# A change to a kernel

A Trainium2 kernel in raw Bass. Each change is traced through the code before it is run; then its result is given, and at the end why.

## The inputs

From the reference program:

~~~python
kernel_name = 'mk_xattn_ffn_d1_seqx_r4_a66b46'
~~~

The reference program's inputs, by name, type and shape:

~~~text
x: float32 [2, 1024, 256]
ctx_1024: float32 [2, 154, 256]
L0_xattn_proj_q: float32 [16, 256, 64]
L0_xattn_bias_q: float32 [1, 16, 1, 64]
L0_xattn_proj_k: float32 [16, 256, 64]
L0_xattn_bias_k: float32 [1, 16, 1, 64]
L0_xattn_proj_v: float32 [16, 256, 64]
L0_xattn_bias_v: float32 [1, 16, 1, 64]
L0_xattn_w_out: float32 [256, 1024]
L0_ffn_w_gate: float32 [704, 256]
L0_ffn_w_up: float32 [704, 256]
L0_ffn_w_down: float32 [256, 704]
~~~

## The kernel

This version passes the check below. Parts that the changes do not touch are left out, as marked.

~~~python
from contextlib import ExitStack
import numpy as np
import concourse.bass as bass
from concourse import mybir
ALU = mybir.AluOpType
ACT = mybir.ActivationFunctionType
AX = mybir.AxisListType
F32 = mybir.dt.float32
F16 = mybir.dt.float16
I32 = mybir.dt.int32
P = 128
B, N, D = 2, 1024, 256
L = 154
H, DK = 16, 64
F = 704
BLOCK = 16
EPS = 1e-5
NEWTON = 4
LN_STEPS = 9 + 3 * NEWTON
KC = D // P
STEPS = N // P
PAIRS = H // 2
PW = 2 * L
QUADS = PAIRS // 2
QW = 2 * PW
SC = H * L
CHUNKS = -(-SC // P)
SCP = CHUNKS * P
GROUPS = CHUNKS // 4
W1 = 2 * F
W1T = W1 // P
GU = F // 2
# ... lines 33 to 45 stand in the diff
def shift(i, s, d):
    return i + (s + d) // 2, (s + d) % 2
def exists(i):
    return not isinstance(i, int) or 0 <= i < STEPS
# ... lines 50 to 55 stand in the diff
    with eng.Fori(first, last) as i:
        body(i)
    for i in range(last, STEPS):
        body(i)
def xattn_ffn_kernel(nc, x, ctx_in, proj_q, bias_q, proj_k, bias_k, proj_v, bias_v, w_out,
                     w_gate, w_up, w_down, out):
    with ExitStack() as ctx:
        def sb(name, shape, dt):
            return ctx.enter_context(nc.sbuf_tensor(name, shape, dt))
        def sem(name):
            return ctx.enter_context(nc.semaphore(name))
        xs = sb("xs", [P, B, STEPS, D], F32)
# ... lines 68 to 74 left out
        wffn = sb("wffn", [P, WALL], F32)
        ident = sb("ident", [P, P], F32)
        biasT = sb("biasT", [P, 3 * PAIRS], F32)
        stats = sb("stats", [P, B * STEPS, 6], F32)
        ln = sb("ln", [P, 10, B * STEPS], F32)
        MEAN, RSTD = 8, 9
        xn = sb("xn", [P, B, D], F32)
        xnT_h = sb("xnT_h", [P, KC, B * P], F16)
        xnT_l = sb("xnT_l", [P, KC, B * P], F16)
        negmax = sb("negmax", [P, 2, H], F32)
# ... lines 85 to 90 stand in the diff
        raw = {n: arena[:, j * RAW:(j + 1) * RAW] for j, n in enumerate("qkvo")}
        arena16 = arena[:, 4 * RAW:6 * RAW].bitcast(F16)
        wk_h, wk_l, wv_h, wv_l = (arena16[:, j * RAW:(j + 1) * RAW].rearrange("p (c n) -> p c n", c=KC)
                                  for j in range(4))
        q_h, q_l = (raw["q"].bitcast(F16)[:, j * RAW:(j + 1) * RAW]
                    .rearrange("p (a t) -> p a t", a=PAIRS) for j in range(2))
        prob = arena[:, RAW:RAW + 2 * SCP].rearrange("p (s n) -> p s n", s=2)
# ... lines 98 to 101 left out
        wtmp = [arena[:, QT0 + j * WSLICE:QT0 + (j + 1) * WSLICE] for j in range(2)]
        wtmp.append(sb("wtmp2", [P, WSLICE], F32)[:, :])
        arena2 = sb("arena2", [P, 4 * B * SCP], F16)
        vbd_h, vbd_l = (arena2[:, j * 2 * B * SCP:(j + 1) * 2 * B * SCP]
# ... lines 106 to 108 left out
        def take(n):
            cursor[0] += n
            assert cursor[0] <= 2 * B * SCP
# ... lines 112 to 132 stand in the diff
        ident_zero, ident_ready = sem("ident_zero"), sem("ident_ready")
        kbd_zero, vbd_zero, pad_zero = sem("kbd_zero"), sem("vbd_zero"), sem("pad_zero")
        bias_ready = sem("bias_ready")
        w_high, w_low = sem("w_high"), sem("w_low")
        job_mm, job_high, job_low = sem("job_mm"), sem("job_high"), sem("job_low")
        stats_done, ln_step = sem("stats_done"), sem("ln_step")
        xn_ready, xt_mm, xt_high, xt_low = sem("xn_ready"), sem("xt_mm"), sem("xt_high"), sem("xt_low")
        q_mm, q_high, q_low = sem("q_mm"), sem("q_high"), sem("q_low")
        scored, max_done, ebias_ready = sem("scored"), sem("max_done"), sem("ebias_ready")
        exp_done, rinv_ready, normed = sem("exp_done"), sem("rinv_ready"), sem("normed")
        pt_mm, pt_high, pt_low = sem("pt_mm"), sem("pt_high"), sem("pt_low")
        mixed, x1_ready = sem("mixed"), sem("x1_ready")
# ... lines 145 to 158 stand in the diff
        J_K = J_CTX + KC
        J_WO = J_K + PAIRS
        J_V = J_WO + PAIRS // 2
        J_VW = J_V + PAIRS
# ... lines 163 to 174 stand in the diff
        wd_tiles = wffn[:, W1T * D:WALL].rearrange("p (r f) -> p r f", r=KC)
        block = ctx.enter_context(nc.Block())
        @block.sync
        def _(sp):
            sp.dma_start(ctx_rows, ctx_in.rearrange("b (s p) d -> p (b s) d", p=L // 2)).then_inc(ld_ctx, 16)
            for j, bias in enumerate((bias_q, bias_k, bias_v)):
                sp.dma_start(bias_rows[j * PAIRS:(j + 1) * PAIRS, :],
                             bias.rearrange("o (a u) z k -> (o a) (u z k)", u=2)).then_inc(ld_bias, 16)
# ... lines 183 to 189 left out
            for b in range(B):
                sp.dma_start(xs[:, b], x[b].rearrange("(i p) d -> p i d", p=P)).then_inc(ld_x, 16)
            load_proj("q", proj_q, ld_q)
            full, rest = F // P, F % P
            sp.dma_start(w_tiles[:, 0:full], w_gate[0:full * P, :].rearrange("(j p) d -> p j d", p=P)).then_inc(ld_ffn, 16)
            sp.dma_start(w_tiles[0:rest, full], w_gate[full * P:F, :]).then_inc(ld_ffn, 16)
            sp.dma_start(w_tiles[rest:P, full], w_up[0:P - rest, :]).then_inc(ld_ffn, 16)
            sp.dma_start(w_tiles[:, full + 1:], w_up[P - rest:F, :].rearrange("(j p) d -> p j d", p=P)).then_inc(ld_ffn, 16)
            sp.dma_start(wd_tiles, w_down.rearrange("(r p) f -> p r f", p=P)).then_inc(ld_ffn, 16)
            def store(i):
                for s in range(B):
                    wait(sp, y_ready, 2 * i + s + 1)
                    sp.dma_start(out[s, bass.ds(i * P, P), :], y[:, s, :]).then_inc(stored[s], 16)
# ... lines 203 to 207 left out
        def _(pe):
# ... lines 209 to 270 left out
            def query(i, j):
                if j == 0:
                    pe.wait_ge(xt_low, i + 1)
                else:
                    pe.wait_ge(q_low, QUADS * i + j)
# ... lines 276 to 281 left out
            def score(i, s, j):
                n = QUADS * (2 * i + s) + j
                if s == 0:
                    pe.wait_ge(q_low, QUADS * i + j + 1)
                wait(pe, exp_done, n - 1)
# ... lines 287 to 291 left out
            def turn_p(i, s, g):
                pe.wait_ge(normed, QUADS * (2 * i + s) + last_quad(g) + 1)
                wait(pe, pt_low, GROUPS * (2 * i + s) + g - 1)
# ... lines 295 to 298 left out
            def mix(i, s, g):
                if g == 0:
                    wait(pe, x1_ready, 2 * i + s)
                pe.wait_ge(pt_low, GROUPS * (2 * i + s) + g + 1)
                for k in range(4):
                    c = 4 * g + k
# ... lines 305 to 310 stand in the diff
                    ni, ns = shift(i, s, 1)
                    for g in range(GROUPS):
                        if g < QUADS and exists(ni): score(ni, ns, g)
                        turn_p(i, s, g)
# ... lines 315 to 320 stand in the diff
                            mix(*shift(i, s, -1), GROUPS - 1)
            pe.wait_ge(w_low, 3)
            turn_x(0)
            for j in range(QUADS):
                query(0, j)
            pe.wait_ge(job_low, J_END)
# ... lines 327 to 351 stand in the diff
                last.then_inc(xqt_mm, 1)
            def gate_up(i, s):
                t = 2 * i + s
                pe.wait_ge(xqt_low, t + 1)
                wait(pe, hid_ready, t)
                for m in range(4):
                    for c in range(KC):
                        last = three(ps[:, m, 0:GU], xnT_h[:, c, 0:P], xnT_l[:, c, 0:P],
                                     w1_h[:, c, m * GU:(m + 1) * GU], w1_l[:, c, m * GU:(m + 1) * GU],
                                     c == 0, c == KC - 1)
                last.then_inc(gu_mm, 1)
            def turn_h(i, s):
                t = 2 * i + s
                pe.wait_ge(hq_done, t + 1)
# ... lines 366 to 395 stand in the diff
                act.wait_ge(ld, 16)
                v = raw[name].rearrange("p (h c k) -> p c h k", c=KC, k=DK)
                for c in range(KC):
                    last = act.activation(high[:, c].rearrange("p (h k) -> p h k", h=H), v[:, c], ACT.Copy, scale=WS)
                last.then_inc(w_high, 1)
            split_proj("k", wk_h, ld_k)
            for c in range(KC):
                act.wait_ge(job_mm, J_CTX + c + 1)
                act.activation(cT_h[:, c], bank(J_CTX + c)[:, 0:B * L], ACT.Copy).then_inc(job_high, 1)
            act.wait_ge(bias_ready, 1)
            act.wait_ge(kbd_zero, 1)
            def heads_out(n, dst_h, col, bcol):
                act.wait_ge(job_mm, n + 1)
# ... lines 409 to 416 left out
            for j in range(PAIRS // 2):
                act.wait_ge(job_mm, J_WO + j + 1)
                act.activation(wot_h[:, 2 * j:2 * j + 2].rearrange("p a d -> p (a d)"), bank(J_WO + j),
                               ACT.Copy, scale=WS).then_inc(job_high, 1)
# ... lines 421 to 425 left out
            for n in range(J_VW, J_END):
                c = 2 * ((n - J_VW) % (CHUNKS // 2))
                act.wait_ge(job_mm, n + 1)
                act.activation(vw[:, (n - J_VW) // (CHUNKS // 2), c:c + 2, 0:D],
                               bank(n).rearrange("p (k d) -> p k d", k=2), ACT.Copy, scale=VWS).then_inc(job_high, 1)
            def x_high(i):
                act.wait_ge(xt_mm, i + 1)
                act.activation(xnT_h[:, :, :].rearrange("p c t -> p (c t)"), ps[:, Q_BANK, :], ACT.Copy).then_inc(xt_high, 1)
            def q_high_part(i, j):
                act.wait_ge(q_mm, QUADS * i + j + 1)
                for k in range(2):
                    last = act.activation(q_h[:, 2 * j + k], ps[:, Q_BANK, k * 256:(k + 1) * 256], ACT.Identity,
                                          bias=biasT[:, 2 * j + k:2 * j + k + 1])
                last.then_inc(q_high, 1)
            def exps(i, s, j):
                act.wait_ge(ebias_ready, QUADS * (2 * i + s) + j + 1)
                for k in range(4):
                    h = 4 * j + k
                    last = act.activation(prob[:, s, h * L:(h + 1) * L],
                                          ps[:, 2 * (j % 2) + k // 2, (k % 2) * L:(k % 2 + 1) * L],
                                          ACT.Exp, bias=ebias[:, s, h:h + 1], scale=LOGIT,
                                          accum_out=rsum[:, s, h:h + 1])
                last.then_inc(exp_done, 1)
            def p_high(i, s, g):
                t = 2 * i + s
# ... lines 451 to 456 stand in the diff
                    ni, ns = shift(i, s, 1)
# ... lines 458 to 463 stand in the diff
            x_high(0)
            for j in range(QUADS):
                q_high_part(0, j)
            act.wait_ge(pad_zero, 1)
# ... lines 468 to 489 stand in the diff
                               scale=1.0 / FS).then_inc(silu_done, 1)
            def h_high(i, s):
# ... lines 492 to 508 stand in the diff
                dve.wait_ge(ld, 16)
                dve.wait_ge(w_high, n)
                v = raw[name].rearrange("p (h c k) -> p c h k", c=KC, k=DK)
                for c in range(KC):
                    last = dve.scalar_tensor_tensor(low[:, c].rearrange("p (h k) -> p h k", h=H), v[:, c], WS,
# ... lines 514 to 516 left out
            dve.wait_ge(job_mm, J_BIAS + 1)
            dve.tensor_scalar(biasT[:, :], bank(J_BIAS)[:, 0:3 * PAIRS], WS, None, ALU.mult).then_inc(bias_ready, 1)
            dve.wait_ge(bias_ready, 1)
            dve.tensor_scalar(ln[:, 7, 0:1], biasT[:, 0:1], 1.0, None, ALU.mult).then_inc(job_low, 1)
            for c in range(KC):
                dve.wait_ge(job_high, c + 1)
                dve.tensor_tensor(cT_l[:, c], bank(J_CTX + c)[:, 0:B * L], cT_h[:, c], ALU.subtract).then_inc(job_low, 1)
            split_proj("k", wk_h, wk_l, ld_k, 1)
            dve.wait_ge(kbd_zero, 2)
            def heads_out(n, dst_h, dst_l, col, bcol):
                dve.wait_ge(job_high, n)
                for u in range(2):
                    r = slice(u * DK, (u + 1) * DK)
                    cols = slice(col + u * L, col + (u + 1) * L)
                    last = dve.scalar_tensor_tensor(dst_l[r, :, cols],
# ... lines 532 to 549 left out
            def layernorm(t0, t1, base):
                st = stats[:, :, :].rearrange("p (b t) k -> p k b t", b=B)[:, :, :, t0:t1]
                r = [ln[:, j].rearrange("p (b t) -> p b t", b=B)[:, :, t0:t1] for j in range(10)]
                step = [base]
                def done(ins, last=True):
                    ins.then_inc(ln_step, 1)
                    step[0] += 1
                    if last:
                        dve.wait_ge(ln_step, step[0])
                done(dve.tensor_tensor(r[0], st[:, 1], st[:, 4], ALU.add), False)
                done(dve.tensor_tensor(r[1], st[:, 1], st[:, 4], ALU.subtract), False)
                done(dve.tensor_tensor(r[2], st[:, 2], st[:, 5], ALU.add))
                done(dve.tensor_scalar(r[MEAN], r[0], 0.5, None, ALU.mult), False)
                done(dve.scalar_tensor_tensor(r[3], r[1], 0.25, r[1], ALU.mult, ALU.mult), False)
                done(dve.tensor_scalar(r[4], r[2], 1.0 / D, EPS, ALU.mult, ALU.add))
                done(dve.tensor_tensor(r[5], r[4], r[3], ALU.add))
                done(dve.tensor_scalar(r[6].bitcast(I32), r[5].bitcast(I32), 1, None, ALU.logical_shift_right))
                done(dve.tensor_scalar(r[RSTD].bitcast(I32), r[6].bitcast(I32), -1.0, float(0x5F375A00), ALU.mult, ALU.add))
                for _ in range(NEWTON):
                    done(dve.scalar_tensor_tensor(r[6], r[RSTD], -0.5, r[RSTD], ALU.mult, ALU.mult))
                    done(dve.tensor_tensor(r[7], r[6], r[5], ALU.mult))
                    done(dve.scalar_tensor_tensor(r[RSTD], r[7], 1.5, r[RSTD], ALU.add, ALU.mult))
                assert step[0] == base + LN_STEPS
# ... lines 573 to 590 left out
            def x_low(i):
                dve.wait_ge(xt_high, i + 1)
                dve.tensor_tensor(xnT_l[:, :, :].rearrange("p c t -> p (c t)"), ps[:, Q_BANK, :],
                                  xnT_h[:, :, :].rearrange("p c t -> p (c t)"), ALU.subtract).then_inc(xt_low, 1)
            def q_low_part(i, j):
                dve.wait_ge(q_high, QUADS * i + j + 1)
                for k in range(2):
                    last = dve.scalar_tensor_tensor(q_l[:, 2 * j + k], ps[:, Q_BANK, k * 256:(k + 1) * 256],
# ... lines 599 to 601 left out
            def row_max(i, s, j):
# ... lines 603 to 608 left out
                dve.tensor_scalar(ebias[:, s, 4 * j:4 * j + 4], negmax[:, s, 4 * j:4 * j + 4], LOGIT, None,
                                  ALU.mult).then_inc(ebias_ready, 1)
            def inverse(i, s, j):
                dve.wait_ge(exp_done, QUADS * (2 * i + s) + j + 1)
                dve.reciprocal(rinv[:, s, 4 * j:4 * j + 4], rsum[:, s, 4 * j:4 * j + 4]).then_inc(rinv_ready, 1)
            def p_low(i, s, g):
                dve.wait_ge(pt_high, GROUPS * (2 * i + s) + g + 1)
                dve.tensor_tensor(pT[:, 1, g, :], ps[:, T_BANK + (s + g) % 2, :], pT[:, 0, g, :],
                                  ALU.subtract).then_inc(pt_low, 1)
            def add_attention(i, s):
                t = 2 * i + s + 1
                xv = xs[:, s, bass.ds(i, 1), :].rearrange("p o d -> p (o d)")
                dve.wait_ge(mixed, GROUPS * t)
# ... lines 622 to 643 stand in the diff
                    ni, ns = shift(i, s, 1)
                    for g in range(GROUPS):
                        if s == 0 and g == 0 and exists(n): normalise_x(n)
                        if g == 1 and exists(shift(i, s, -1)[0]): add_attention(*shift(i, s, -1))
                        if g < QUADS and exists(ni): row_max(ni, ns, g)
                        if g > 0 and exists(ni): inverse(ni, ns, g - 1)
# ... lines 650 to 664 stand in the diff
            x_low(0)
            for j in range(QUADS):
                q_low_part(0, j)
            for j in range(QUADS):
# ... lines 669 to 747 stand in the diff
                               pattern=[[-1, P]], channel_multiplier=1).then_inc(ident_ready, 1)
            for t in (kbd_h, kbd_l):
                pool.memset(t[:, :, :, :].rearrange("p b a n -> p (b a n)").bitcast(F32), 0.0).then_inc(kbd_zero, 1)
            for j in range(2):
                pool.memset(arena2[:, j * 2 * B * SCP:(j + 1) * 2 * B * SCP].bitcast(F32), 0.0).then_inc(vbd_zero, 1)
            pool.wait_ge(job_mm, J_VW)
            pool.memset(prob[:, :, SC:SCP], 0.0).then_inc(pad_zero, 1)
            def norm(i, s, j):
                pool.wait_ge(rinv_ready, QUADS * (2 * i + s) + j + 1)
# ... lines 757 to 809 stand in the diff
    import numpy as _np
    import concourse.bacc as _bacc
    from concourse import mybir as _mybir
# ... lines 813 to 823 left out
~~~

## The check

Each version is built for the chip and then run in the instruction-level simulator with its race detector on. The run must end, and the outputs must be finite and agree with the reference within bounds. A version can fail by a data race, a semaphore race, a deadlock, NaN or inf, wrong values, a read of memory that it has not written, or a refusal by the build. The simulator fills memory that was never written with NaN and refuses most reads of bytes that still belong to an earlier tile. The race detector takes semaphore waits and drains, with what follows from them, as order. Queue order serves between TensorE's matmuls and transposes, except in the row-tile case below; on another engine it does not order a compute instruction's write after an earlier compute instruction's read, whatever the distance. It also counts as data races, when nothing orders them, two engines on one PSUM bank and 32-partition quadrant, reads included; two matmuls from different row tiles of one tiling mode into one bank and quadrant; and two Pool instructions in which different Q7 cores both read or both write the same 16 partitions, the cores being counted from each operand's start partition. A wait on an engine's compute instruction covers its earlier compute instructions. Most reads of SBUF or PSUM bytes last written under another tensor's name are refused, padding included.

## Change 1, to the kernel above

~~~diff
--- before.py
+++ after.py
@@ -33,13 +33,15 @@
 FC = -(-F // P)
 FP_ = FC * P
 WALL = W1T * D + KC * F
-WSLICE = WALL // STEPS
+W_STEPS = 6
+WSLICE = WALL // W_STEPS
 WS = 16.0
 VWS = 1.0 / 16.0
 VW_SCALE = WS * WS * VWS
 LOGIT = 1.0 / (WS * WS * DK ** 0.5)
 FS = 32.0
 HS = 16.0
+LAG = 3
 MAGIC = 1.5 * 2.0 ** 22
 SIXTH = float(np.float32(1) / np.float32(6))
 BELOW = 1.0 - 2.0 ** -24
@@ -50,6 +52,8 @@
 def wait(eng, sem, value):
     if not isinstance(value, int) or value > 0:
         eng.wait_ge(sem, value)
+def step_of(t):
+    return t // 2, t % 2
 def steps(eng, body, first=1, last=STEPS - 1):
     for i in range(first):
         body(i)
@@ -85,6 +89,7 @@
         ebias = sb("ebias", [P, 2, H], F32)
         rsum = sb("rsum", [P, 2, H], F32)
         rinv = sb("rinv", [P, 2, H], F32)
+        minus_magic = sb("minus_magic", [P, 1], F32)
         bias_rows = sb("bias_rows", [3 * PAIRS, P], F32)
         RAW = H * KC * DK
         arena = sb("arena", [P, 6 * RAW], F32)
@@ -112,21 +117,30 @@
             return a2[:, cursor[0] - n:cursor[0]]
         w1_h, w1_l = (take(KC * W1 // 2).bitcast(F16).rearrange("p (c n) -> p c n", c=KC) for _ in range(2))
         wdT = take(FC * D).bitcast(F16).rearrange("p (c n) -> p c n", c=FC)
-        hq = take(FP_)
+        hq = take(2 * FP_).rearrange("p (s n) -> p s n", s=2)
         hT_h, hT_l = (take(FP_ // 2).bitcast(F16) for _ in range(2))
         silu = take(F)
-        hid = arena[:, RAW + 3 * F + 3 * D:RAW + 5 * F + 3 * D].rearrange("p (s n) -> p s n", s=2)
-        h_v, h_e, h_m = (arena[:, RAW + j * F:RAW + (j + 1) * F] for j in range(3))
+        mark = [RAW]
+        def over(n):
+            mark[0] += n
+            assert mark[0] <= 6 * RAW
+            return arena[:, mark[0] - n:mark[0]]
+        x_tmp = tuple(over(2 * D) for _ in range(3))
+        assert mark[0] <= RAW + SCP
+        hid = over(2 * F).rearrange("p (s n) -> p s n", s=2)
+        h_tmp = [tuple(over(F) for _ in range(3)) for _ in range(2)]
         y = take(2 * D).rearrange("p (s n) -> p s n", s=2)
         xq = take(2 * D).rearrange("p (s n) -> p s n", s=2)
-        blk = sb("blk", [P, 3, 2, 3, F // BLOCK], F32)
+        xnorm = take(2 * D).rearrange("p (s n) -> p s n", s=2)
+        blk_w = sb("blk_w", [P, 3, F // BLOCK], F32)
+        blk_h = sb("blk_h", [P, 2, 3, F // BLOCK], F32)
+        blk_x = sb("blk_x", [P, 4, 2 * D // BLOCK], F32)
         vw16 = vw[:, B - 1].rearrange("p c n -> p (c n)")
         cT_h, cT_l = (vw16[:, j * KC * B * L:(j + 1) * KC * B * L].rearrange("p (c n) -> p c n", c=KC) for j in range(2))
         ctx_rows = vw16[0:L // 2, 2 * KC * B * L:2 * KC * B * L + 4 * B * D].bitcast(F32).rearrange("p (j d) -> p j d", j=2 * B)
-        x_tmp = tuple(arena[:, RAW + 3 * F + j * D:RAW + 3 * F + (j + 1) * D] for j in range(3))
         ps = ctx.enter_context(nc.psum_tensor("ps", [P, 8, 512], F32))
         T_BANK, O_BANK, Q_BANK = 4, 6, 7
-        HT_BANK, XT_BANK, D_BANK = 4, 6, 7
+        HT_BANK, D_BANK, XT_BANK = 4, 6, 7
         RING = 6
         ld_ctx, ld_k, ld_v, ld_o = sem("ld_ctx"), sem("ld_k"), sem("ld_v"), sem("ld_o")
         ld_x, ld_q, ld_ffn, ld_bias = sem("ld_x"), sem("ld_q"), sem("ld_ffn"), sem("ld_bias")
@@ -145,14 +159,14 @@
         wscaled, wvalued, wgrid = sem("wscaled"), sem("wvalued"), sem("wgrid")
         wq_round, wq_done = sem("wq_round"), sem("wq_done")
         wt_mm, wt_high, wt_low, pad2_zero = sem("wt_mm"), sem("wt_high"), sem("wt_low"), sem("pad2_zero")
-        xnorm, xscaled, xvalued, xgrid = sem("xnorm"), sem("xscaled"), sem("xvalued"), sem("xgrid")
-        xq_round, xq_done = sem("xq_round"), sem("xq_done")
+        xnormed, xscaled, xvalued, xpower = sem("xnormed"), sem("xscaled"), sem("xvalued"), sem("xpower")
+        xmagic, xgrid, xq_round, xq_done = sem("xmagic"), sem("xgrid"), sem("xq_round"), sem("xq_done")
         xqt_mm, xqt_high, xqt_low = sem("xqt_mm"), sem("xqt_high"), sem("xqt_low")
         gu_mm, silu_done, hid_ready = sem("gu_mm"), sem("silu_done"), sem("hid_ready")
-        hscaled, hvalued, hgrid = sem("hscaled"), sem("hvalued"), sem("hgrid")
-        hq_round, hq_done = sem("hq_round"), sem("hq_done")
+        hscaled, hvalued, hpower = sem("hscaled"), sem("hvalued"), sem("hpower")
+        hmagic, hgrid, hq_round, hq_done = sem("hmagic"), sem("hgrid"), sem("hq_round"), sem("hq_done")
         ht_mm, ht_high, ht_low = sem("ht_mm"), sem("ht_high"), sem("ht_low")
-        down_mm, y_ready = sem("down_mm"), sem("y_ready")
+        down_mm, y_copied, y_ready = sem("down_mm"), sem("y_copied"), sem("y_ready")
         stored = [sem("stored0"), sem("stored1")]
         J_BIAS = 0
         J_CTX = 1
@@ -163,12 +177,18 @@
         J_END = J_VW + B * CHUNKS // 2
         WT_JOBS = [("w1", c, j) for c in range(KC) for j in range(0, W1T, 4)] + \
                   [("wd", 0, j) for j in range(0, FC, 2)]
+        def jobs_of(g):
+            return range(2 * g, min(2 * g + 2, len(WT_JOBS)))
         def bank(n):
             return ps[:, n % RING, :]
         def pairs_of(c):
             return [p for p in range(PAIRS) if PW * p < P * (c + 1) and PW * (p + 1) > P * c]
-        def spread(k, s, r, n):
-            return blk[:, k, s, r, 0:n // BLOCK].unsqueeze(2).to_broadcast([P, n // BLOCK, BLOCK])
+        def spread(v):
+            return v.unsqueeze(2).to_broadcast([P, v.shape[1], BLOCK])
+        def blocks(v):
+            return v.rearrange("p (b e) -> p b e", e=BLOCK)
+        def both(v):
+            return v.rearrange("p s n -> p (s n)")
         def last_quad(g):
             return min(QUADS - 1, (512 * g + 511) // QW)
         w_tiles = wffn[:, 0:W1T * D].rearrange("p (j d) -> p j d", j=W1T)
@@ -305,6 +325,24 @@
                     last = three(ps[:, O_BANK, 0:D], pT[:, 0, g, k * P:(k + 1) * P], pT[:, 1, g, k * P:(k + 1) * P],
                                  vw[:, s, c, 0:D], vw[:, s, c, D:2 * D], c == 0, c == CHUNKS - 1)
                 last.then_inc(mixed, 1)
+            def turn_weights(g):
+                if g == 0:
+                    pe.wait_ge(wq_done, W_STEPS)
+                    pe.wait_ge(exp_done, 2 * STEPS * QUADS)
+                for n in jobs_of(g):
+                    kind, c, j0 = WT_JOBS[n]
+                    wait(pe, wt_low, n - 3)
+                    o = ps[:, n % 4, :]
+                    if kind == "w1":
+                        for k in range(min(4, W1T - j0)):
+                            last = pe.transpose(o[:, k * P:(k + 1) * P], w_tiles[:, j0 + k, c * P:(c + 1) * P], ident[:, :])
+                    else:
+                        for k in range(2):
+                            m = min(P, F - (j0 + k) * P)
+                            for r in range(KC):
+                                last = pe.transpose(o[0:m, k * D + r * P:k * D + (r + 1) * P],
+                                                    wd_tiles[:, r, (j0 + k) * P:(j0 + k) * P + m], ident[:, :])
+                    last.then_inc(wt_mm, 1)
             def attention(i):
                 n = i + 1
                 for s in range(B):
@@ -315,6 +353,7 @@
                         if s == 0 and g == 1 and exists(n): turn_x(n)
                         if s == 0 and g >= 2 and exists(n): query(n, g - 2)
                         if s == 1 and g == 1 and exists(n): query(n, QUADS - 1)
+                        if not exists(ni): turn_weights(g)
                         if g > 0:
                             mix(i, s, g - 1)
                         elif exists(shift(i, s, -1)[0]):
@@ -327,25 +366,9 @@
             for j in range(QUADS):
                 score(0, 0, j)
             steps(pe, attention)
-            mix(STEPS - 1, 1, GROUPS - 1)
-            pe.wait_ge(wq_done, STEPS)
-            pe.wait_ge(x1_ready, 2 * STEPS)
-            for n, (kind, c, j0) in enumerate(WT_JOBS):
-                wait(pe, wt_low, n - 3)
-                o = ps[:, n % 4, :]
-                if kind == "w1":
-                    for k in range(min(4, W1T - j0)):
-                        last = pe.transpose(o[:, k * P:(k + 1) * P], w_tiles[:, j0 + k, c * P:(c + 1) * P], ident[:, :])
-                else:
-                    for k in range(2):
-                        m = min(P, F - (j0 + k) * P)
-                        for r in range(KC):
-                            last = pe.transpose(o[0:m, k * D + r * P:k * D + (r + 1) * P],
-                                                wd_tiles[:, r, (j0 + k) * P:(j0 + k) * P + m], ident[:, :])
-                last.then_inc(wt_mm, 1)
             def turn_xq(i, s):
                 t = 2 * i + s
-                pe.wait_ge(xq_done, t + 1)
+                pe.wait_ge(xq_done, i + 1)
                 wait(pe, xqt_low, t)
                 for c in range(KC):
                     last = pe.transpose(ps[:, XT_BANK, c * P:(c + 1) * P], xq[:, s, c * P:(c + 1) * P], ident[:, :])
@@ -366,30 +389,31 @@
                 wait(pe, ht_low, t)
                 for c in range(FC):
                     last = pe.transpose(ps[:, HT_BANK + c // 4, (c % 4) * P:(c % 4 + 1) * P],
-                                        hq[:, c * P:(c + 1) * P], ident[:, :])
+                                        hq[:, s, c * P:(c + 1) * P], ident[:, :])
                 last.then_inc(ht_mm, 1)
             def down(i, s):
                 t = 2 * i + s
                 pe.wait_ge(ht_low, t + 1)
-                wait(pe, y_ready, t)
+                wait(pe, y_copied, t)
                 for c in range(FC):
                     last = three(ps[:, D_BANK, 0:D], hT_h[:, c * P:(c + 1) * P], hT_l[:, c * P:(c + 1) * P],
                                  wdT[:, c, 0:D], wdT[:, c, D:2 * D], c == 0, c == FC - 1)
                 last.then_inc(down_mm, 1)
             def ffn(i):
                 for s in range(B):
-                    before = shift(i, s, -2)
-                    after = shift(i, s, 1)
+                    before, after = shift(i, s, -LAG), shift(i, s, 1)
                     gate_up(i, s)
                     if exists(before[0]): turn_h(*before)
                     if exists(after[0]): turn_xq(*after)
                     if exists(before[0]): down(*before)
+            turn_xq(0, 0)
+            mix(STEPS - 1, 1, GROUPS - 1)
             pe.wait_ge(wt_low, len(WT_JOBS))
-            turn_xq(0, 0)
+            pe.wait_ge(x1_ready, 2 * STEPS)
             steps(pe, ffn, first=2)
-            for s in range(B):
-                turn_h(STEPS - 1, s)
-                down(STEPS - 1, s)
+            for t in range(2 * STEPS - LAG, 2 * STEPS):
+                turn_h(*step_of(t))
+                down(*step_of(t))
         @block.scalar
         def _(act):
             def split_proj(name, high, ld):
@@ -451,6 +475,35 @@
                 act.wait_ge(pt_mm, GROUPS * t + g + 1)
                 wait(act, mixed, GROUPS * (t - 1) + g + 1)
                 act.activation(pT[:, 0, g, :], ps[:, T_BANK + (s + g) % 2, :], ACT.Copy).then_inc(pt_high, 1)
+            def weights_high(g):
+                if g == 0:
+                    act.wait_ge(pad2_zero, 1)
+                for n in jobs_of(g):
+                    kind, c, j0 = WT_JOBS[n]
+                    act.wait_ge(wt_mm, n + 1)
+                    o = ps[:, n % 4, :]
+                    if kind == "w1":
+                        w = min(4, W1T - j0) * P
+                        last = act.activation(w1_h[:, c, j0 * P:j0 * P + w], o[:, 0:w], ACT.Copy, scale=FS)
+                    else:
+                        for k in range(2):
+                            m = min(P, F - (j0 + k) * P)
+                            last = act.activation(wdT[0:m, j0 + k, 0:D], o[0:m, k * D:(k + 1) * D], ACT.Copy, scale=FS)
+                    last.then_inc(wt_high, 1)
+            def magic(tmp, power, done, t):
+                _, e, m = tmp
+                act.wait_ge(power, t + 1)
+                act.activation(m, e, ACT.Relu, scale=MAGIC, bias=minus_magic[:, 0:1]).then_inc(done, 1)
+                act.wait_ge(done, 2 * t + 1)
+                act.activation(m, m, ACT.Copy, bias=MAGIC).then_inc(done, 1)
+            def magic_x(i):
+                magic(x_tmp, xpower, xmagic, i)
+            def magic_h(i, s):
+                magic(h_tmp[s], hpower, hmagic, 2 * i + s)
+            def xq_high(i, s):
+                act.wait_ge(xqt_mm, 2 * i + s + 1)
+                act.activation(xnT_h[:, :, 0:P], ps[:, XT_BANK, 0:D].rearrange("p (c t) -> p c t", c=KC),
+                               ACT.Copy).then_inc(xqt_high, 1)
             def attention(i):
                 n = i + 1
                 for s in range(B):
@@ -458,6 +511,9 @@
                     for g in range(GROUPS):
                         if g > 0 and exists(ni): exps(ni, ns, g - 1)
                         p_high(i, s, g)
+                        if not exists(ni):
+                            weights_high(g)
+                            if g in (1, 3): magic_x(g // 2)
                         if s == 0 and g == 1 and exists(n): x_high(n)
                         if s == 0 and g >= 2 and exists(n): q_high_part(n, g - 2)
                         if s == 1 and g == 1 and exists(n): q_high_part(n, QUADS - 1)
@@ -468,22 +524,6 @@
             for j in range(QUADS):
                 exps(0, 0, j)
             steps(act, attention)
-            act.wait_ge(pad2_zero, 1)
-            for n, (kind, c, j0) in enumerate(WT_JOBS):
-                act.wait_ge(wt_mm, n + 1)
-                o = ps[:, n % 4, :]
-                if kind == "w1":
-                    w = min(4, W1T - j0) * P
-                    act.activation(w1_h[:, c, j0 * P:j0 * P + w], o[:, 0:w], ACT.Copy, scale=FS).then_inc(wt_high, 1)
-                else:
-                    for k in range(2):
-                        m = min(P, F - (j0 + k) * P)
-                        last = act.activation(wdT[0:m, j0 + k, 0:D], o[0:m, k * D:(k + 1) * D], ACT.Copy, scale=FS)
-                    last.then_inc(wt_high, 1)
-            def xq_high(i, s):
-                act.wait_ge(xqt_mm, 2 * i + s + 1)
-                act.activation(xnT_h[:, :, 0:P], ps[:, XT_BANK, 0:D].rearrange("p (c t) -> p c t", c=KC),
-                               ACT.Copy).then_inc(xqt_high, 1)
             def silu_gate(i, s):
                 act.wait_ge(gu_mm, 2 * i + s + 1)
                 act.activation(silu.rearrange("p (m n) -> p m n", m=2), ps[:, 0:2, 0:GU], ACT.Silu,
@@ -492,17 +532,24 @@
                 act.wait_ge(ht_mm, 2 * i + s + 1)
                 act.activation(hT_h, ps[:, HT_BANK:HT_BANK + 2, :].rearrange("p a n -> p (a n)")[:, 0:FP_],
                                ACT.Copy, scale=HS).then_inc(ht_high, 1)
+            def y_copy(i, s):
+                act.wait_ge(down_mm, 2 * i + s + 1)
+                wait(act, stored[s], 16 * i)
+                act.activation(y[:, s], ps[:, D_BANK, 0:D], ACT.Copy, scale=1.0 / (HS * FS)).then_inc(y_copied, 1)
             def ffn(i):
                 for s in range(B):
-                    before = shift(i, s, -2)
-                    after = shift(i, s, 1)
+                    before, after = shift(i, s, -LAG), shift(i, s, 1)
                     silu_gate(i, s)
                     if exists(before[0]): h_high(*before)
                     if exists(after[0]): xq_high(*after)
+                    if exists(before[0]): y_copy(*before)
+                    if s == 1 and exists(i + 2): magic_x(i + 2)
+                    magic_h(i, s)
             xq_high(0, 0)
-            steps(act, ffn)
-            for s in range(B):
-                h_high(STEPS - 1, s)
+            steps(act, ffn, first=3, last=STEPS - 2)
+            for t in range(2 * STEPS - LAG, 2 * STEPS):
+                h_high(*step_of(t))
+                y_copy(*step_of(t))
         @block.vector
         def _(dve):
             def split_proj(name, high, low, ld, n):
@@ -622,22 +669,65 @@
                 dve.scalar_tensor_tensor(xv, ps[:, O_BANK, 0:D], 1.0 / VW_SCALE, xv, ALU.mult, ALU.add).then_inc(x1_ready, 1)
                 dve.wait_ge(x1_ready, t)
                 row_stats(s, i).then_inc(stats_done, 1)
-            def block_scales(src, n, k, s, done, t):
-                amax, scale, inv = (blk[:, k, s, r, 0:n // BLOCK] for r in range(3))
-                dve.tensor_reduce(amax, src.rearrange("p (b e) -> p b e", e=BLOCK), AX.X, ALU.max,
-                                  apply_absolute_value=True).then_inc(done, 1)
+            def block_scales(src, r, done, t):
+                amax, scale, inv = r
+                dve.tensor_reduce(amax, blocks(src), AX.X, ALU.max, apply_absolute_value=True).then_inc(done, 1)
                 dve.wait_ge(done, 3 * t + 1)
                 dve.tensor_scalar(scale, amax, SIXTH, 1e-12, ALU.mult, ALU.max).then_inc(done, 1)
                 dve.wait_ge(done, 3 * t + 2)
                 dve.reciprocal(inv, scale).then_inc(done, 1)
-            def to_grid(tmp, valued, done, t):
-                v, e, m = tmp
+            def power(tmp, valued, done, t):
+                v, e, _ = tmp
                 dve.wait_ge(valued, t + 1)
                 dve.tensor_scalar(e.bitcast(I32), v.bitcast(I32), 0x7F800000, None, ALU.bitwise_and).then_inc(done, 1)
-                dve.wait_ge(done, 3 * t + 1)
-                dve.tensor_scalar(m, e, 1.0, MAGIC, ALU.max, ALU.mult).then_inc(done, 1)
-                dve.wait_ge(done, 3 * t + 2)
+            def grid(tmp, magic_done, done, t):
+                v, e, m = tmp
+                dve.wait_ge(magic_done, 2 * t + 2)
                 dve.scalar_tensor_tensor(e, v, BELOW, m, ALU.mult, ALU.add).then_inc(done, 1)
+            def weights_to_grid(i):
+                v, e, m = wtmp
+                dve.wait_ge(wscaled, 3 * i + 3)
+                dve.tensor_tensor(blocks(v), blocks(wffn[:, bass.ds(i * WSLICE, WSLICE)]), spread(blk_w[:, 2]),
+                                  ALU.mult).then_inc(wvalued, 1)
+                dve.wait_ge(wvalued, i + 1)
+                dve.tensor_scalar(e.bitcast(I32), v.bitcast(I32), 0x7F800000, None, ALU.bitwise_and).then_inc(wgrid, 1)
+                dve.wait_ge(wgrid, 3 * i + 1)
+                dve.tensor_scalar(m, e, 1.0, MAGIC, ALU.max, ALU.mult).then_inc(wgrid, 1)
+                dve.wait_ge(wgrid, 3 * i + 2)
+                dve.scalar_tensor_tensor(e, v, BELOW, m, ALU.mult, ALU.add).then_inc(wgrid, 1)
+            def weights_low(g):
+                for n in jobs_of(g):
+                    kind, c, j0 = WT_JOBS[n]
+                    dve.wait_ge(wt_high, n + 1)
+                    o = ps[:, n % 4, :]
+                    if kind == "w1":
+                        w = min(4, W1T - j0) * P
+                        last = dve.scalar_tensor_tensor(w1_l[:, c, j0 * P:j0 * P + w], o[:, 0:w], FS,
+                                                        w1_h[:, c, j0 * P:j0 * P + w], ALU.mult, ALU.subtract)
+                    else:
+                        for k in range(2):
+                            m = min(P, F - (j0 + k) * P)
+                            last = dve.scalar_tensor_tensor(wdT[0:m, j0 + k, D:2 * D], o[0:m, k * D:(k + 1) * D], FS,
+                                                            wdT[0:m, j0 + k, 0:D], ALU.mult, ALU.subtract)
+                    last.then_inc(wt_low, 1)
+            def scales_x(i):
+                for s in range(B):
+                    last = dve.tensor_scalar(xnorm[:, s], xs[:, s, bass.ds(i, 1), :].rearrange("p o d -> p (o d)"),
+                                             ln[:, MEAN, bass.ds(s * STEPS + i, 1)], ln[:, RSTD, bass.ds(s * STEPS + i, 1)],
+                                             ALU.subtract, ALU.mult)
+                last.then_inc(xnormed, 1)
+                dve.wait_ge(xnormed, i + 1)
+                block_scales(both(xnorm), [blk_x[:, r] for r in range(3)], xscaled, i)
+            def power_x(i):
+                wait(dve, xq_done, i)
+                power(x_tmp, xvalued, xpower, i)
+            def grid_x(i):
+                grid(x_tmp, xmagic, xgrid, i)
+                dve.tensor_scalar(blk_x[:, 3], blk_x[:, 1], 1.0, None, ALU.mult).then_inc(xgrid, 1)
+            def xq_low(i, s):
+                dve.wait_ge(xqt_high, 2 * i + s + 1)
+                dve.tensor_tensor(xnT_l[:, :, 0:P], ps[:, XT_BANK, 0:D].rearrange("p (c t) -> p c t", c=KC),
+                                  xnT_h[:, :, 0:P], ALU.subtract).then_inc(xqt_low, 1)
             def attention(i):
                 n = i + 1
                 for s in range(B):
@@ -650,15 +740,19 @@
                         p_low(i, s, g)
                         if s == 0 and g == 1 and exists(n): x_low(n)
                         if s == 0 and g >= 2 and exists(n): q_low_part(n, g - 2)
-                        if s == 1 and g == 0:
-                            block_scales(wffn[:, bass.ds(i * WSLICE, WSLICE)], WSLICE, 0, 0, wscaled, i)
+                        w = s == 1 and not (isinstance(i, int) and i >= W_STEPS)
+                        if w and g == 0:
+                            block_scales(wffn[:, bass.ds(i * WSLICE, WSLICE)], [blk_w[:, r] for r in range(3)], wscaled, i)
                         if s == 1 and g == 1 and exists(n): q_low_part(n, QUADS - 1)
-                        if s == 1 and g == 3:
-                            w = wffn[:, bass.ds(i * WSLICE, WSLICE)].rearrange("p (b e) -> p b e", e=BLOCK)
-                            dve.wait_ge(wscaled, 3 * i + 3)
-                            dve.tensor_tensor(wtmp[0].rearrange("p (b e) -> p b e", e=BLOCK), w,
-                                              spread(0, 0, 2, WSLICE), ALU.mult).then_inc(wvalued, 1)
-                            to_grid(wtmp, wvalued, wgrid, i)
+                        if w and g == 3: weights_to_grid(i)
+                        if not exists(n) and s == 0 and g == 2:
+                            dve.wait_ge(stats_done, 4 * STEPS - 2)
+                            layernorm(0, STEPS - 1, LN_STEPS)
+                        if not exists(ni):
+                            if g in (0, 2): scales_x(g // 2)
+                            weights_low(g)
+                            if g in (1, 3): power_x(g // 2)
+                            if g == 2: grid_x(0)
             for n in range(J_VW, J_END):
                 vw_low(n)
             normalise_x(0)
@@ -669,79 +763,49 @@
                 row_max(0, 0, j)
                 inverse(0, 0, j)
             dve.wait_ge(ld_ffn, 80)
-            steps(dve, attention)
+            steps(dve, attention, last=W_STEPS)
+            xq_low(0, 0)
             add_attention(STEPS - 1, 1)
             dve.wait_ge(stats_done, 4 * STEPS)
-            layernorm(0, STEPS, LN_STEPS)
-            for n, (kind, c, j0) in enumerate(WT_JOBS):
-                dve.wait_ge(wt_high, n + 1)
-                o = ps[:, n % 4, :]
-                if kind == "w1":
-                    w = min(4, W1T - j0) * P
-                    dve.scalar_tensor_tensor(w1_l[:, c, j0 * P:j0 * P + w], o[:, 0:w], FS, w1_h[:, c, j0 * P:j0 * P + w],
-                                             ALU.mult, ALU.subtract).then_inc(wt_low, 1)
-                else:
-                    for k in range(2):
-                        m = min(P, F - (j0 + k) * P)
-                        last = dve.scalar_tensor_tensor(wdT[0:m, j0 + k, D:2 * D], o[0:m, k * D:(k + 1) * D], FS,
-                                                        wdT[0:m, j0 + k, 0:D], ALU.mult, ALU.subtract)
-                    last.then_inc(wt_low, 1)
-            def scales_x(i, s):
-                t = 2 * i + s
-                wait(dve, xqt_mm, t - 1)
-                dve.tensor_scalar(xq[:, s], xs[:, s, bass.ds(i, 1), :].rearrange("p o d -> p (o d)"),
-                                  ln[:, MEAN, bass.ds(s * STEPS + i, 1)], ln[:, RSTD, bass.ds(s * STEPS + i, 1)],
-                                  ALU.subtract, ALU.mult).then_inc(xnorm, 1)
-                dve.wait_ge(xnorm, t + 1)
-                block_scales(xq[:, s], D, 1, s, xscaled, t)
-            def xq_low(i, s):
-                dve.wait_ge(xqt_high, 2 * i + s + 1)
-                dve.tensor_tensor(xnT_l[:, :, 0:P], ps[:, XT_BANK, 0:D].rearrange("p (c t) -> p c t", c=KC),
-                                  xnT_h[:, :, 0:P], ALU.subtract).then_inc(xqt_low, 1)
+            layernorm(STEPS - 1, STEPS, 2 * LN_STEPS)
             def hidden(i, s):
                 t = 2 * i + s
                 dve.wait_ge(silu_done, t + 1)
                 dve.scalar_tensor_tensor(hid[:, s].rearrange("p (m n) -> p m n", m=2), ps[:, 2:4, 0:GU], 1.0 / FS,
                                          silu.rearrange("p (m n) -> p m n", m=2), ALU.mult, ALU.mult).then_inc(hid_ready, 1)
             def scales_h(i, s):
-                dve.wait_ge(hid_ready, 2 * i + s + 1)
-                block_scales(hid[:, s], F, 2, s, hscaled, 2 * i + s)
+                t = 2 * i + s
+                dve.wait_ge(hid_ready, t + 1)
+                block_scales(hid[:, s], [blk_h[:, s, r] for r in range(3)], hscaled, t)
+            def power_h(i, s):
+                t = 2 * i + s
+                wait(dve, hq_done, t - 1)
+                power(h_tmp[s], hvalued, hpower, t)
+            def grid_h(i, s):
+                grid(h_tmp[s], hmagic, hgrid, 2 * i + s)
             def h_low(i, s):
                 dve.wait_ge(ht_high, 2 * i + s + 1)
                 dve.scalar_tensor_tensor(hT_l, ps[:, HT_BANK:HT_BANK + 2, :].rearrange("p a n -> p (a n)")[:, 0:FP_],
                                          HS, hT_h, ALU.mult, ALU.subtract).then_inc(ht_low, 1)
-            def finish(i, s):
-                t = 2 * i + s
-                dve.wait_ge(down_mm, t + 1)
-                wait(dve, stored[s], 16 * i)
-                xv = xs[:, s, bass.ds(i, 1), :].rearrange("p o d -> p (o d)")
-                dve.scalar_tensor_tensor(y[:, s], ps[:, D_BANK, 0:D], 1.0 / (HS * FS), xv, ALU.mult, ALU.add).then_inc(y_ready, 1)
             def ffn(i):
                 for s in range(B):
-                    third, second, first = shift(i, s, -3), shift(i, s, -2), shift(i, s, -1)
-                    after, later = shift(i, s, 1), shift(i, s, 2)
-                    if exists(third[0]): finish(*third)
-                    if exists(first[0]): scales_h(*first)
-                    if exists(later[0]): scales_x(*later)
                     hidden(i, s)
-                    if exists(second[0]): h_low(*second)
-                    if exists(after[0]): xq_low(*after)
-                    if exists(first[0]): to_grid((h_v, h_e, h_m), hvalued, hgrid, 2 * first[0] + first[1])
-                    if exists(later[0]): to_grid(x_tmp, xvalued, xgrid, 2 * later[0] + later[1])
-            for s in range(B):
-                scales_x(0, s)
-                to_grid(x_tmp, xvalued, xgrid, s)
-            xq_low(0, 0)
-            steps(dve, ffn, first=3)
-            finish(STEPS - 2, 1)
-            scales_h(STEPS - 1, 1)
-            h_low(STEPS - 1, 0)
-            to_grid((h_v, h_e, h_m), hvalued, hgrid, 2 * STEPS - 1)
-            finish(STEPS - 1, 0)
-            h_low(STEPS - 1, 1)
-            finish(STEPS - 1, 1)
+                    if exists(shift(i, s, -LAG)[0]): h_low(*shift(i, s, -LAG))
+                    if exists(shift(i, s, 1)[0]): xq_low(*shift(i, s, 1))
+                    scales_h(i, s)
+                    if exists(shift(i, s, -1)[0]): grid_h(*shift(i, s, -1))
+                    if s == 0 and exists(i + 1): grid_x(i + 1)
+                    if s == 0 and exists(i + 2): scales_x(i + 2)
+                    if s == 1 and exists(i + 2): power_x(i + 2)
+                    power_h(i, s)
+            steps(dve, ffn, first=2, last=STEPS - 2)
+            h_low(*step_of(2 * STEPS - 3))
+            grid_h(STEPS - 1, 1)
+            for t in range(2 * STEPS - 2, 2 * STEPS):
+                h_low(*step_of(t))
         @block.gpsimd
         def _(pool):
+            pool.memset(minus_magic[:, :], -MAGIC)
             pool.memset(ident[:, :], 0.0).then_inc(ident_zero, 1)
             pool.wait_ge(ident_zero, 1)
             pool.affine_select(out=ident[:, :], in_=ident[:, :], compare_op=ALU.not_equal, fill=1.0, base=0,
@@ -757,53 +821,59 @@
                 v = prob[:, s, j * QW:(j + 1) * QW].rearrange("p (h n) -> p h n", h=4)
                 pool.tensor_tensor(v, v, rinv[:, s, 4 * j:4 * j + 4].unsqueeze(2).to_broadcast([P, 4, L]),
                                    ALU.mult).then_inc(normed, 1)
-            def value(src, n, k, s, tmp, scaled, valued, t):
+            def value(v, src, inv, scaled, valued, t):
                 pool.wait_ge(scaled, 3 * t + 3)
-                pool.tensor_tensor(tmp[0].rearrange("p (b e) -> p b e", e=BLOCK), src.rearrange("p (b e) -> p b e", e=BLOCK),
-                                   spread(k, s, 2, n), ALU.mult).then_inc(valued, 1)
-            def round_off(dst, n, k, s, tmp, grid, rounded, done, t):
-                _, e, m = tmp
-                pool.wait_ge(grid, 3 * t + 3)
+                pool.tensor_tensor(blocks(v), blocks(src), spread(inv), ALU.mult).then_inc(valued, 1)
+            def round_off(dst, e, m, scale, rounded, done, t):
                 pool.tensor_tensor(e, e, m, ALU.subtract).then_inc(rounded, 1)
                 pool.wait_ge(rounded, t + 1)
-                pool.tensor_tensor(dst.rearrange("p (b e) -> p b e", e=BLOCK), e.rearrange("p (b e) -> p b e", e=BLOCK),
-                                   spread(k, s, 1, n), ALU.mult).then_inc(done, 1)
+                pool.tensor_tensor(blocks(dst), blocks(e), spread(scale), ALU.mult).then_inc(done, 1)
+            def value_x(i):
+                value(x_tmp[0], both(xnorm), blk_x[:, 2], xscaled, xvalued, i)
+            def round_x(i):
+                wait(pool, xqt_mm, 2 * i)
+                pool.wait_ge(xgrid, 2 * i + 2)
+                round_off(both(xq), x_tmp[1], x_tmp[2], blk_x[:, 3], xq_round, xq_done, i)
             for j in range(QUADS):
                 norm(0, 0, j)
             def attention(i):
-                w = wffn[:, bass.ds(i * WSLICE, WSLICE)]
                 for s in range(B):
                     ni, ns = shift(i, s, 1)
-                    if exists(ni): norm(ni, ns, 0)
-                    for j in range(1, QUADS):
+                    for j in range(QUADS):
                         if exists(ni): norm(ni, ns, j)
-                    if s == 1: round_off(w, WSLICE, 0, 0, wtmp, wgrid, wq_round, wq_done, i)
-            steps(pool, attention)
+                    if s == 1 and not (isinstance(i, int) and i >= W_STEPS):
+                        pool.wait_ge(wgrid, 3 * i + 3)
+                        round_off(wffn[:, bass.ds(i * WSLICE, WSLICE)], wtmp[1], wtmp[2], blk_w[:, 1],
+                                  wq_round, wq_done, i)
+            pool.wait_ge(job_mm, J_END)
             pool.memset(wdT[:, FC - 1, :].bitcast(F32), 0.0)
-            pool.memset(hq[:, F:FP_], 0.0).then_inc(pad2_zero, 1)
-            h_tmp = (h_v, h_e, h_m)
-            def value_x(i, s):
-                value(xq[:, s], D, 1, s, x_tmp, xscaled, xvalued, 2 * i + s)
-            def round_x(i, s):
-                round_off(xq[:, s], D, 1, s, x_tmp, xgrid, xq_round, xq_done, 2 * i + s)
+            pool.memset(hq[:, :, F:FP_], 0.0).then_inc(pad2_zero, 1)
+            steps(pool, attention, last=W_STEPS)
+            value_x(0)
+            round_x(0)
+            value_x(1)
             def value_h(i, s):
-                value(hid[:, s], F, 2, s, h_tmp, hscaled, hvalued, 2 * i + s)
+                value(h_tmp[s][0], hid[:, s], blk_h[:, s, 2], hscaled, hvalued, 2 * i + s)
             def round_h(i, s):
-                wait(pool, ht_mm, 2 * i + s)
-                round_off(hq[:, 0:F], F, 2, s, h_tmp, hgrid, hq_round, hq_done, 2 * i + s)
+                t = 2 * i + s
+                wait(pool, ht_mm, t - 1)
+                pool.wait_ge(hgrid, t + 1)
+                round_off(hq[:, s, 0:F], h_tmp[s][1], h_tmp[s][2], blk_h[:, s, 1], hq_round, hq_done, t)
+            def add_x1(i, s):
+                pool.wait_ge(y_copied, 2 * i + s + 1)
+                pool.tensor_tensor(y[:, s], y[:, s], xs[:, s, bass.ds(i, 1), :].rearrange("p o d -> p (o d)"),
+                                   ALU.add).then_inc(y_ready, 1)
             def ffn(i):
                 for s in range(B):
-                    first, later = shift(i, s, -1), shift(i, s, 2)
-                    if exists(first[0]): value_h(*first)
-                    if exists(later[0]): value_x(*later)
-                    if exists(first[0]): round_h(*first)
-                    if exists(later[0]): round_x(*later)
-            for s in range(B):
-                value_x(0, s)
-                round_x(0, s)
-            steps(pool, ffn)
-            value_h(STEPS - 1, 1)
+                    value_h(i, s)
+                    if exists(shift(i, s, -1)[0]): round_h(*shift(i, s, -1))
+                    if s == 0 and exists(i + 1): round_x(i + 1)
+                    if s == 0 and exists(i + 2): value_x(i + 2)
+                    if exists(shift(i, s, -LAG)[0]): add_x1(*shift(i, s, -LAG))
+            steps(pool, ffn, first=2, last=STEPS - 2)
             round_h(STEPS - 1, 1)
+            for t in range(2 * STEPS - LAG, 2 * STEPS):
+                add_x1(*step_of(t))
 _INS = ['x', 'ctx_1024', 'L0_xattn_proj_q', 'L0_xattn_bias_q', 'L0_xattn_proj_k', 'L0_xattn_bias_k',
         'L0_xattn_proj_v', 'L0_xattn_bias_v', 'L0_xattn_w_out', 'L0_ffn_w_gate', 'L0_ffn_w_up', 'L0_ffn_w_down']
 def kernel(**inputs):
~~~

### Trace

1. The hunks, in order.
 - Constants: `W_STEPS = 6` gives a larger `WSLICE`; `LAG = 3`; `step_of` is added.
 - Buffers: `minus_magic` is new. `hq` gets two slots. `x_tmp`, `hid` and `h_tmp[2]` are laid over `arena`. `xnorm`, `blk_w`, `blk_h` and `blk_x` are new. `D_BANK` is 6 and `XT_BANK` is 7.
 - Semaphores: `xnormed`, `xpower`, `xmagic`, `hpower`, `hmagic` and `y_copied` are new.
 - PE: weight transposes move into the last attention half-step; `turn_xq` waits on pairs; `down` waits on `y_copied`; the lag is 3.
 - ACT: `weights_high` moves; `magic` and `y_copy` are new.
 - DVE: the grid is split into `power` and `grid`; `scales_x` covers both samples; layernorm runs in two parts; `finish` is removed.
 - Pool: `minus_magic` and the pads are set earlier; `add_x1` is new; the round order changes.

2. Sizes. WALL = 11·256 + 2·704 = 4224, so WSLICE = 704, or 44 blocks, which matches `blk_w`'s F/16 = 44. The takes are 2816 (w1), 1536 (wdT), 1536 (hq), 768 (hT), 704 (silu) and 3·512 (y, xq, xnorm): 8896 of 10240 words. `over` runs 2048 → 3584 (below 4608) → 4992 → 9216 of 12288. `QT0` stands in left-out lines, so the end of `wtmp` cannot be summed. The rest fits.

3. Is `minus_magic` ordered before `magic` reads it? Its memset carries no increment, but it precedes Pool's `kbd_zero` memsets, and ACT runs `act.wait_ge(kbd_zero, 1)`. A wait covers earlier Pool instructions. The arithmetic Relu(MAGIC·e − MAGIC) + MAGIC equals MAGIC·max(e,1). The Trainium skill's ScalarE page allows a per-partition pointer bias and an immediate. Closed.

4. Weight transposes at (7,1). There are 9 jobs, two per group, in banks 0 to 3. `exp_done` reaches 2·8·4 = 64 from exps issued at (7,0), so the score banks are free. Job 4 waits `wt_low` 1, given by `weights_low(0)` one group earlier. `pad2_zero` comes before Pool's attention loop. PE runs `mix(7,0,4)` at g = 0, before DVE's `add_attention(7,0)` at g = 1. No cycle appears.

5. The x pipeline at (7,1). DVE g=0 runs `scales_x(0)`; Pool then runs `value_x(0)`; DVE g=1 runs `power_x(0)`; ACT runs `magic_x(0)`; DVE g=2 runs `grid_x(0)`; Pool runs `round_x(0)` and `value_x(1)`; `power_x(1)` waits `xq_done` 1. It runs without a hang. `x_tmp` lies over `prob[:, 0]`, last transposed at (7,0); DVE's `p_low(7,0,4)` follows those transposes and precedes `xscaled`, on which Pool waits.

6. Does `blk_x[:, 3]` hold step 0's scale? At g = 2 the order is `if g in (0, 2): scales_x(g // 2)` and then `if g == 2: grid_x(0)`. `scales_x(1)` writes `blk_x[:, 1]` through `block_scales`, and `grid_x(0)` afterwards copies `blk_x[:, 1]` into `blk_x[:, 3]`. `round_x(0)` therefore multiplies step 0's grid values by step 1's scales. In `ffn` the order is `grid_x(i + 1)` before `scales_x(i + 2)`, which is right. Rows 0 to 127 of both samples get finite but wrong quantised inputs. This is a value fault, seen at the comparison.

7. PSUM in the FFN. Bank 7 is free of queries by then. Bank 6 is protected by `pe.wait_ge(x1_ready, 2 * STEPS)` and then `y_copied`. Bank 4/5 reuse waits `ht_low`. Gate and up reuse waits `hid_ready`. `y[:, s]` is rewritten only after `stored[s]` reaches 16·i. Each closes at its quoted wait.

8. The h buffers are reused every two steps. `h_tmp[s]`: `power_h(t)` waits `hq_done` ≥ t−1, so step t−2 is done with e; Pool's own `hgrid` wait covers v. `hid[:, s]` is rewritten after `hvalued` for t−2, waited by `power_h(t-2)`. `hq[:, s]` waits `ht_mm` t−1. The remaining slot is `blk_h[:, s, 1]`, the scale: `scales_h(t)` writes it on DVE, and `round_h(t-2)` reads it on Pool through `spread(scale)`. Which wait orders the write after that read?

9. Trip t = 2, slot 0. Pool trip 0 is `value_h(0)`, `round_x(1)`, `value_x(2)`; trip 1 is `value_h(1)`, `round_h(0)`. DVE trip 1 is `hidden(1)`, `xq_low(1,0)`, `scales_h(1)`, `grid_h(0)`, `power_x(2)`, `power_h(1)`. Its Pool waits are `xq_done` 2 and `xvalued` 3, both from Pool trip 0, and `hvalued` 2, from `value_h(1)`, which precedes `round_h(0)`. `power_h(1)`'s `wait(dve, hq_done, t - 1)` has value 0 and is not emitted.

10. DVE trip 2 then runs `hidden(2)`, `xq_low(1,1)` and `scales_h(2)`. `hidden(2)` waits `silu_done` 3, behind `gu_mm` 3. PE reaches `gate_up(2)` with no `turn_h`, since LAG is 3. `xq_low(1,1)` rests on `xq_done` 2, again Pool trip 0. `scales_h(2)` waits only `hid_ready` 3 and its own `hscaled`. The first wait covering `round_h(0)` is `hq_done` 1 in `power_h(2)`, after the scale has been written.

11. Might another path close it on a middle trip? For odd t = 2i+1, `xq_low(i+1,0)` rests on `round_x(i+1)`, which Pool issues after `round_h(t-2)`; that parity is ordered. For even t = 6, `h_low(3)` reaches back to `hq_done` 4, which is `round_h(3)`, while the read in question is `round_h(4)`. `xq_low(3,1)` rests on `xq_done` 4, from Pool trip 4, one before `round_h(4)` in trip 5. ACT's `y_copy` depends on older stores. Every even trip from 2 stays open. The Trainium skill's overview says engines are independent unless a semaphore stands between them, so the read and write are unordered.

12. Weighing. The stale scale of step 6 is certain but shows only in the output comparison. The unordered write of `blk_h[:, 0, 1]` by `scales_h` against Pool's read in `round_h` follows from the wait graph and should be reported by the race detector during the run, at FFN trip 2. The forecast is a data race, with wrong values behind it.

Verdict before the run: it fails with a data race (chance of passing: 4 in 100).

### Result

The version failed with a data race.

~~~text
RaceCondition: Single-core race (core 0)
WRITE(blk_h) without proper synchronization with prior op READ(blk_h) which is Pool instruction #102, but this WRITE is only synchronized with Pool instructions through #100.
Prior Instruction I-4019 :  PL TensorTensor wait:S[hq_round]>=1 out=[dt.float32@arena2_set+4352:[[10240, 128], [1, 704]]] in=[dt.float32@arena_set+5696:[[12288, 128], [1, 704]], dt.float32@blk_h_set+44:[[264, 128], [1, 44], [0, 16]]] op=AluOpType.mult  update:S[hq_done]++1
Current Instruction I-3598 : DVE TensorScalarPtr wait:S[hscaled]>=7 out=[dt.float32@blk_h_set+44:[[264, 128], [1, 44]]] in=[dt.float32@blk_h_set:[[264, 128], [1, 44]], 0.1666666716337204, 0.000000000001] op0=AluOpType.mult reverse0=False op1=AluOpType.max reverse1=False apply_transpose=False is_tensor_scalar_addr=False is_scalar_tensor_tensor=False is_tensor_tensor_scan=False negate_second_output=False  update:S[hscaled]++1
~~~

## Trying a fix

Steps 8 to 10 found this fault. The current DVE write to `blk_h_set+44` waits `S[hscaled]>=7`, so it is `scales_h(2)`. The prior Pool read, #102 with `S[hq_round]>=1`, is `round_h(0)`. Coverage ends at #100. Step 6's scale order also needs mending.

~~~diff
--- before.py
+++ after.py
@@ -750,8 +750,8 @@
                             layernorm(0, STEPS - 1, LN_STEPS)
                         if not exists(ni):
+                            if g == 2: grid_x(0)
                             if g in (0, 2): scales_x(g // 2)
                             weights_low(g)
                             if g in (1, 3): power_x(g // 2)
-                            if g == 2: grid_x(0)
             for n in range(J_VW, J_END):
                 vw_low(n)
@@ -776,4 +776,5 @@
             def scales_h(i, s):
                 t = 2 * i + s
+                wait(dve, hq_done, t - 1)
                 dve.wait_ge(hid_ready, t + 1)
                 block_scales(hid[:, s], [blk_h[:, s, r] for r in range(3)], hscaled, t)
~~~

`scales_h(t)` now waits for `hq_done` t-1, which covers `round_h(t-2)`. Pool issues that round in slot t-1, and it needs only `grid_h(t-2)` from the same slot, so no cycle forms. `grid_x(0)` now copies the scale before `scales_x(1)` replaces it; ACT's `magic_x(0)` already precedes `p_high` for g = 2, and the `xnormed` wait covers the copy. The main risk is an overlap resting on left-out lines, such as `QT0`, that the first race hid. Chance of passing: 85 in 100.

The patched version passed the check.

The pass confirms that the `blk_h` race is gone; no chip ran it. The wait cures it, but now also holds `grid_h(t-1)` and the x work behind `round_h(t-2)`; `power_h`'s copy is redundant. The swapped `grid_x(0)` was not tested alone. "needs only `grid_h(t-2)`" is false: Pool first runs `value_h(t-1)`, behind `scales_h(t-1)`, and waits `ht_mm` t-3, from `turn_h(t-4)`. Neither needs `scales_h(t)`.

## Why change 1 failed

The rule is that a write must be synchronised with the earlier read, and a wait later in the writer's queue cannot supply that. `power_h`'s wait guarded `h_tmp` but not the scale.

The earlier kernel reused the slot too: `finish(*third)` ran before `scales_h(*first)`, and its `down_mm` wait reached back through PE to `hq_done`. The change removed `finish`, raised the lag to 3 and moved `scales_h` from `first` to the current step, so what `h_low` waits for reaches back only to `round_h(t-3)`.

The Trainium skill's architecture page calls unsynchronised concurrent access a real hazard; a chip could quantise with one step's inverse and rescale with another's scale.

The trace in hindsight. The forecast of a data race was right, and steps 8 to 10 decided it. Step 11's even-trip claim agrees, though only t = 2 is reported. Its "that parity is ordered" for odd t fails at the last trip, t = 15: there is no `xq_low(8,0)`, and `h_low(12)` reaches only `round_h(12)`, so the write after `round_h(13)`'s read is open there too. The wait in the patched version covers that trip as well.

Step 4 has two slips. "two per group" fails at g = 4, which holds one of the 9 jobs. "one group earlier" is wrong: job 4 is in group 2, so `weights_low(0)` is two groups earlier.

Step 6 reads the order correctly: `scales_x(1)` overwrites `blk_x[:, 1]` before `grid_x(0)` copies it. Step 12 calls that scale stale, but it is the newer one, step 1's. Step 6's "seen at the comparison", which step 12 builds on with "wrong values behind it", does not follow from the order: how far the wrong scale moves the outputs against the bounds was never worked out. The race ended the first run, and the patched version has the order swapped, so its pass does not bear the claim out.

Step 2 left the end of `wtmp` open on unprinted lines.

To carry over. When a change removes a stage or lengthens a pipeline lag, list every buffer the next trip rewrites, small scale vectors included, and check that waits covering every earlier reader, directly or through other engines, stand before the first such write rather than in a later helper.
